# A change to a kernel

A Trainium2 kernel in Tile. Each change is traced through the code before it is run; then its result is given, and at the end why.

## The inputs

From the reference program:

~~~python
kernel_name = 'mk_conv_preact_d2_conv_nchw256_38b39b'
~~~

The reference program's inputs, by name, type and shape:

~~~text
x: float32 [8, 256, 64, 64]
L0_conv_w_qkv: float32 [768, 256]
L0_conv_w_kg: float32 [36, 192]
L0_conv_b_kg: float32 [36]
L0_conv_alpha: float32 []
L0_conv_beta: float32 []
L0_conv_w_proj: float32 [256, 256]
L1_conv_w_off: float32 [27, 256, 3, 3]
L1_conv_b_off: float32 [27]
L1_conv_w: float32 [256, 256, 3, 3]
~~~

## The kernel

This version passes the check below.

~~~python
from contextlib import ExitStack
import numpy as np
import concourse.bass as bass
import concourse.tile as tile
from concourse import mybir
from concourse._compat import with_exitstack
F32 = mybir.dt.float32
I32 = mybir.dt.int32
AF = mybir.ActivationFunctionType
ALU = mybir.AluOpType
AX = mybir.AxisListType
PSUM = bass.MemoryType.PSUM
DRAM = bass.MemoryType.DRAM
P = 128
C = 256
NT = C // P
H = W = 64
L = H * W
WP = W + 2
R = 8
N = R * W
NB = N // P
NC = H // R
KK = 9
HEADS = 4
NOM = 27
ENTRIES = (H + 2) * WP + 1
ES = 2 * C
TJ = 6
TP = R * WP // TJ
T = 8
KT = T + 2
NK = KT * KT
TC = W // T
NH = 2
GROUP = 8
EPS = 1e-5
SLOTS = NC * KK
BLOCKS = SLOTS * NB
SUM_AHEAD = 6
SCALE_AHEAD = SUM_AHEAD + 2
GATHERS = 10
LEAD = SUM_AHEAD + GATHERS
STEPS = 2 * SLOTS
STEPS_AHEAD = 12
STEPS_FIRST = 7 + 1
@with_exitstack
def preact_kernel(ctx: ExitStack, tc: tile.TileContext, a: dict, out: bass.AP):
    nc = tc.nc
    x = a["x"]
    B = x.shape[0]
    const = ctx.enter_context(tc.tile_pool(name="const", bufs=1))
    dram = ctx.enter_context(tc.tile_pool(name="dram", bufs=1, space=DRAM))
    image = const.tile([P, NT, L], F32, tag="x", name="x")
    kept = [dram.tile([P, NT, L], F32, tag=f"x1{i}", name=f"x1{i}") for i in range(2)]
    sources = x.rearrange("b (t p) l -> b p t l", p=P)
    def load_chunk(b, c, queue=nc.sync):
        s = slice(c * N, (c + 1) * N)
        queue.dma_start(image[:, :, s], sources[b][:, :, s])
    def const_tile(name, shape, queue=nc.scalar):
        t = const.tile(shape, F32, tag=name, name=name)
        queue.dma_start(t, a[name])
        return t
    for c in (0, 2, 4, 6, 7):
        load_chunk(0, c)
    gp = ctx.enter_context(tc.tile_pool(name="gp", bufs=GATHERS))
    w_qkv = [gp.tile([96, 4, C], F32, tag="g", name=f"w_qkv{i}") for i in range(2)]
    for i in range(2):
        nc.scalar.dma_start(w_qkv[i], a["w_qkv"][:, 4 * i : 4 * i + 4, :])
    w_kgT = gp.tile([96, 8, KK], F32, tag="g", name="w_kgT")
    nc.scalar.dma_start(w_kgT, a["w_kgT"])
    for c in (1, 3, 5):
        load_chunk(0, c, nc.scalar)
    alpha = const_tile("alpha", [P, 1])
    gmat = const_tile("gmat", [P, P])
    bkg = const_tile("bkg", [P, 1])
    w_qkvT = const_tile("w_qkvT", [P, NT, 3 * C])
    ident = const_tile("ident", [P, P])
    near_k = const_tile("near_k", [P, NK])
    spread = const_tile("spread", [P, NK], nc.sync)
    near = const_tile("near", [NK, T * T], nc.sync)
    turn_y = const_tile("turn_y", [P, 3, KK], nc.sync)
    turn_x = const_tile("turn_x", [P, 3, 3], nc.sync)
    beta = const_tile("beta", [P, 1], nc.sync)
    w_projT = const_tile("w_projT", [P, NT, C], nc.sync)
    w_off = const_tile("w_off", [P, NT, KK, 32], nc.sync)
    b_off = const_tile("b_off", [P, 1], nc.sync)
    base = const_tile("base", [P, NC * NB, 2 * KK], nc.sync)
    eps = const.tile([P, 1], F32, tag="eps", name="eps")
    nc.vector.memset(eps, EPS)
    one = const.tile([P, 1], F32, name="one")
    nc.vector.memset(one, 1.0)
    wts2 = []
    for i in range(2):
        t = const.tile([P, NB, HEADS, 32], F32, tag=f"wts{i}", name=f"wts{i}")
        nc.vector.memset(t, 0.0)
        wts2.append(t)
    xns = [const.tile([P, NT, R + 2, WP], F32, tag=f"xn{i}", name=f"xn{i}") for i in range(3)]
    for t in xns:
        nc.gpsimd.memset(t, 0.0)
    kt = const.tile([P, NT, R + 2, WP], F32, tag="k", name="k")
    vt = const.tile([P, NT, TC, KT, KT], F32, tag="v", name="v")
    nc.gpsimd.memset(kt, 0.0)
    nc.gpsimd.memset(vt, 0.0)
    w_effT = const.tile([P, NT, P // 2], F32, tag="w_effT", name="w_effT")
    nc.vector.memset(w_effT, 0.0)
    zero = gp.tile([P, 4 * C], F32, tag="g", name="zero")[:, :ES]
    nc.vector.memset(zero, 0.0)
    tables = []
    for i in range(min(2, B)):
        t = dram.tile([ENTRIES, ES], F32, tag=f"table{i}", name=f"table{i}")
        tables.append(t)
        nc.sync.dma_start(t[:WP], zero[:WP])
        for o in range(H * WP, ENTRIES, P):
            n = min(P, ENTRIES - o)
            nc.sync.dma_start(t[o : o + n], zero[:n])
    w_conv = const_tile("w_conv", [P, NT, KK, C], nc.sync)
    p1 = ctx.enter_context(tc.tile_pool(name="p1", bufs=1))
    p2 = ctx.enter_context(tc.tile_pool(name="p2", bufs=2))
    wp = ctx.enter_context(tc.tile_pool(name="wp", bufs=4))
    ps_a = ctx.enter_context(tc.tile_pool(name="ps_a", bufs=4, space=PSUM))
    ps_t = ctx.enter_context(tc.tile_pool(name="ps_t", bufs=2, space=PSUM))
    ps_o = ctx.enter_context(tc.tile_pool(name="ps_o", bufs=NT, space=PSUM))
    def psum_a(name):
        return ps_a.tile([P, 512], F32, tag="a", name=name)
    class Norm:
        def __init__(self, stats, name):
            self.name = name
            self.mv = mv = p1.tile([P, NT, 2], F32, tag="mv", name=f"mv_{name}")
            for ct in range(NT):
                nc.vector.bn_aggr(mv[:, ct, :], stats[:, ct].rearrange("p c s -> p (c s)"))
        def means(self):
            mv, name = self.mv, self.name
            ps = psum_a(f"gn_{name}")
            nc.tensor.matmul(ps[:, 0:NT], gmat, mv[:, :, 0], start=True, stop=True)
            self.gn = gn = p2.tile([P, 2, NT], F32, tag="gn", name=f"gn_{name}")
            nc.vector.tensor_copy(gn[:, 0, :], ps[:, 0:NT])
            self.d = d = p1.tile([P, NT], F32, tag="gnd", name=f"gnd_{name}")
            nc.vector.tensor_sub(d, mv[:, :, 0], gn[:, 0, :])
            nc.vector.tensor_mul(d, d, d)
            nc.vector.tensor_add(d, d, mv[:, :, 1])
        def ready(self):
            gn, name = self.gn, self.name
            ps = psum_a(f"gv_{name}")
            nc.tensor.matmul(ps[:, 0:NT], gmat, self.d, start=True, stop=True)
            std = p1.tile([P, NT], F32, tag="gns", name=f"gns_{name}")
            nc.scalar.activation(std, ps[:, 0:NT], AF.Sqrt, bias=eps)
            nc.vector.reciprocal(gn[:, 1, :], std)
            return gn
    def folded():
        ps = psum_a("eff")[:, : NT * HEADS * KK].rearrange(
            "p (c h k) -> p c h k", c=NT, h=HEADS
        )
        for ct in range(NT):
            for h in range(HEADS):
                for i in range(2):
                    nc.tensor.matmul(
                        ps[:, ct, h, :],
                        w_qkv[h // 2][:, 2 * (h % 2) + i, ct * P : (ct + 1) * P],
                        w_kgT[:, 2 * h + i, :],
                        start=(i == 0),
                        stop=(i == 1),
                    )
        return ps
    def fold(ps):
        for ct in range(NT):
            nc.vector.tensor_scalar(
                w_effT[:, ct, 0 : HEADS * KK],
                ps[:, ct].rearrange("p h k -> p (h k)"),
                alpha,
                None,
                ALU.mult,
            )
        nc.vector.tensor_scalar(bkg, bkg, alpha, None, ALU.mult)
    def normed(xt, gn, c, at, above=None, cts=range(NT)):
        xn = xns[at]
        lo, hi = max(0, R * c - 1), min(H, R * c + R + 1)
        if above is not None:
            kept = 2 if c + 1 < NC else 1
            lo += kept
            nc.vector.tensor_scalar(
                xn[:, :, 0:kept, 1 : W + 1],
                xns[above][:, :, R : R + kept, 1 : W + 1],
                one,
                None,
                ALU.mult,
            )
        if c == 0 and 0 in cts:
            nc.vector.memset(xn[:, :, 0, :], 0.0)
        if c == NC - 1 and 0 in cts:
            nc.vector.memset(xn[:, :, R + 1, :], 0.0)
        even = lo + (hi - lo) // 2 * 2
        for a, b in [(lo, even)] + [(even, hi)] * (even < hi):
            o = a - (R * c - 1)
            for ct in cts:
                nc.vector.tensor_scalar(
                    xn[:, ct, o : o + b - a, 1 : W + 1],
                    xt[:, ct, a * W : b * W].rearrange("p (r w) -> p r w", w=W),
                    gn[:, 0, ct : ct + 1],
                    gn[:, 1, ct : ct + 1],
                    ALU.subtract,
                    ALU.mult,
                )
        return xn
    def strided(t, step, n, offset, size):
        ap = [list(d) for d in t.ap]
        return bass.AP(
            tensor=t.tensor, offset=t.offset + offset, ap=[ap[0], [step, n], *ap[1:-1], [1, size]]
        )
    def window(t, ct, k):
        dy, dx = divmod(k, 3)
        if ct is None:
            return t[:, :, dy : dy + R, dx : dx + W]
        return t[:, ct, dy : dy + R, dx : dx + W]
    stats0: dict = {}
    norm0: dict = {}
    def first_stats(b, c):
        if c == 0:
            stats0[b] = p2.tile([P, NT, NC, 6], F32, tag="stats0", name=f"stats0_{b}")
        for ct in range(NT):
            nc.vector.bn_stats(
                stats0[b][:, ct, c, :], image[:, ct, c * N : (c + 1) * N]
            )
        if c == NC - 1:
            norm0[b] = Norm(stats0[b], f"0_{b}")
    class Attention:
        G = NB * HEADS
        def __init__(self, b, c, xn, stats):
            self.c, self.u, self.xn, self.stats = c, f"{b}_{c}", xn, stats
            self.xt, self.b = image, b
        def q(self, m):
            if m == 0:
                self.qt = p1.tile([P, NT, N], F32, tag="q", name=f"q_{self.u}")
            ps = psum_a(f"psq_{self.u}_{m}")
            for ct in range(NT):
                nc.tensor.matmul(
                    ps,
                    w_qkvT[:, ct, m * P : (m + 1) * P],
                    window(self.xn, ct, 4),
                    start=(ct == 0),
                    stop=(ct == NT - 1),
                )
            nc.scalar.copy(
                self.qt[:, m].rearrange("p (t y x) -> p y t x", y=T, x=T),
                ps.rearrange("p (y t x) -> p y t x", y=T, x=T),
            )
        def carry_k(self):
            if self.c + 1 < NC:
                nc.scalar.copy(kt[:, :, 0:2, :], kt[:, :, R : R + 2, :])
        def carry_v(self):
            if self.c + 1 < NC:
                nc.scalar.copy(
                    vt[:, :, :, 0:2, :].rearrange("p c t y x -> p (c t) (y x)"),
                    vt[:, :, :, R : R + 2, :].rearrange("p c t y x -> p (c t) (y x)"),
                )
        def keyed(self, which, m, to):
            for lo, hi in [(0, 2)] * (self.c == 0) + [(2, R + 2)]:
                ps = psum_a(f"ps{'qkv'[which]}_{self.u}_{lo}_{m}")
                o = which * C + m * P
                for ct in range(NT):
                    nc.tensor.matmul(
                        ps[:, : (hi - lo) * W],
                        w_qkvT[:, ct, o : o + P],
                        self.xn[:, ct, lo:hi, 1 : W + 1],
                        start=(ct == 0),
                        stop=(ct == NT - 1),
                    )
                to(lo, hi, ps[:, : (hi - lo) * W].rearrange("p (r w) -> p r w", w=W))
        def k(self, m):
            self.keyed(
                1, m, lambda lo, hi, ps: nc.scalar.copy(kt[:, m, lo:hi, 1 : W + 1], ps)
            )
        def v(self, m):
            def to(lo, hi, ps):
                nc.scalar.copy(
                    vt[:, m, 1 : TC - 1, lo:hi, :], strided(ps, T, TC - 2, T - 1, KT)
                )
                nc.scalar.copy(
                    strided(vt[:, m, 0, lo:hi, :], (TC - 1) * NK - 1, 2, 1, KT - 1),
                    strided(ps, W - KT + 1, 2, 0, KT - 1),
                )
            self.keyed(2, m, to)
        def products(self, jj):
            if jj == 0:
                self.qk = p1.tile([P, NB, NT, 2, NK], F32, tag="qk", name=f"qk_{self.u}")
            qk = self.qk
            self.both = both = [psum_a(f"qk_{self.u}_{jj}_{h}") for h in range(2)]
            for ct in range(NT):
                for j in range(2):
                    for t in range(2):
                        o = 2 * (2 * jj + j) + t
                        for h in range(2):
                            r = slice(64 * h, 64 * h + 64)
                            n = (2 * j + ct) * NK
                            nc.tensor.matmul(
                                both[h][64 * t : 64 * t + 64, n : n + NK],
                                self.qt[r, ct, o * T * T : (o + 1) * T * T],
                                kt[r, ct, :, T * o : T * o + KT],
                                start=True,
                                stop=True,
                            )
            o = 4 * (jj + 1) * T * T
            holds[:] = [self.qt[:, NT - 1, o - 1 : o]]
        def masked(self, jj):
            for h in range(2):
                nc.vector.tensor_mul(
                    self.qk[:, 2 * jj : 2 * jj + 2, :, h, :],
                    self.both[h][:, : 4 * NK].rearrange("p (j c k) -> p j c k", j=2, c=NT),
                    near_k.unsqueeze(1).unsqueeze(1).to_broadcast([P, 2, NT, NK]),
                )
        def logits_1(self):
            G = self.G
            qk = self.qk.rearrange("p j c h (y x) -> p (j c h y) x", x=KT)
            by = p1.tile([P, G * KT, 3], F32, tag="tw", name=f"by_{self.u}")
            nc.vector.tensor_reduce(
                by, qk[:, :, 0:9].rearrange("p g (a x) -> p g x a", x=3), AX.X, ALU.add
            )
            nc.vector.tensor_add(by[:, :, 0], by[:, :, 0], qk[:, :, 9])
            self.by = by.rearrange("p (g y) x -> p g (y x)", y=KT)
        def logits_2(self):
            G, by = self.G, self.by
            self.lt = lt = p1.tile([P, G, KK], F32, tag="lt", name=f"lt_{self.u}")
            nc.vector.tensor_reduce(
                lt, by[:, :, 0:27].rearrange("p g (a k) -> p g k a", k=KK), AX.X, ALU.add
            )
            nc.vector.tensor_add(lt[:, :, 0:3], lt[:, :, 0:3], by[:, :, 27:30])
        def generated(self):
            ps = psum_a(f"gen_{self.u}")
            for ct in range(NT):
                nc.tensor.matmul(
                    ps[64 * ct : 64 * ct + 64, :],
                    w_effT[:, ct],
                    window(self.xn, ct, 4),
                    start=True,
                    stop=True,
                )
            self.gs = gs = p1.tile([P, N], F32, tag="gs", name=f"gs_{self.u}")
            nc.scalar.activation(
                gs.rearrange("p (t y x) -> p y t x", y=T, x=T),
                ps.rearrange("p (y t x) -> p y t x", y=T, x=T),
                AF.Identity,
                bias=bkg,
            )
        def turned(self):
            ps = psum_a(f"gt_{self.u}")
            for j in range(NB):
                nc.tensor.transpose(
                    ps[:, j * P : (j + 1) * P], self.gs[:, j * P : (j + 1) * P], ident
                )
            self.gt = ps
        def summed(self):
            ps, n = self.gt, HEADS * KK
            self.kb = kb = p1.tile([P, self.G, KK], F32, tag="kb", name=f"kb_{self.u}")
            nc.vector.tensor_reduce(
                kb.rearrange("p (j h) k -> p j (h k)", j=NB),
                ps.rearrange("p (j c k) -> p j k c", j=NB, c=NT)[:, :, 0:n],
                AX.X,
                ALU.add,
            )
        def softmax_1(self):
            G, u, lt = self.G, self.u, self.lt
            mx = p1.tile([P, G], F32, tag="mx", name=f"mx_{u}")
            nc.vector.tensor_reduce(mx, lt, AX.X, ALU.max)
            nc.vector.tensor_sub(lt, lt, mx.unsqueeze(2).to_broadcast([P, G, KK]))
            nc.scalar.activation(lt, lt, AF.Exp)
        def softmax_2(self):
            G, e = self.G, self.lt
            sm = p1.tile([P, G], F32, tag="sm", name=f"sm_{self.u}")
            nc.vector.tensor_reduce(sm, e, AX.X, ALU.add)
            nc.vector.reciprocal(sm, sm)
            nc.vector.tensor_mul(e, e, sm.unsqueeze(2).to_broadcast([P, G, KK]))
        def twisted(self):
            G, kb, u = self.G, self.kb, self.u
            tw = p1.tile([P, G, 3, KK], F32, tag="tw", name=f"tw_{u}")
            nc.vector.tensor_mul(
                tw,
                kb.unsqueeze(2).to_broadcast([P, G, 3, KK]),
                turn_y.unsqueeze(1).to_broadcast([P, G, 3, KK]),
            )
            nc.vector.tensor_reduce(
                kb.rearrange("p g (a x) -> p g a x", a=3),
                tw.rearrange("p g a (y x) -> p g a x y", y=3),
                AX.X,
                ALU.add,
            )
            tw = p1.tile([P, G * 3, 3, 3], F32, tag="tw", name=f"tx_{u}")
            nc.vector.tensor_mul(
                tw,
                kb.rearrange("p g (a x) -> p (g a) x", a=3)
                .unsqueeze(2)
                .to_broadcast([P, G * 3, 3, 3]),
                turn_x.unsqueeze(1).to_broadcast([P, G * 3, 3, 3]),
            )
            nc.vector.tensor_reduce(
                kb.rearrange("p g (a c) -> p (g a) c", c=3), tw, AX.X, ALU.add
            )
        def softmax_3(self):
            nc.vector.scalar_tensor_tensor(
                wts2[self.c % 2].rearrange("p j h k -> p (j h) k")[:, :, 0:KK],
                self.lt,
                beta,
                self.kb,
                ALU.mult,
                ALU.add,
            )
        def weights(self):
            ps = psum_a(f"w_{self.u}")
            for j in range(NB):
                nc.tensor.transpose(
                    ps[:, j * P : (j + 1) * P],
                    wts2[self.c % 2][:, j].rearrange("p h k -> p (h k)"),
                    ident,
                )
            self.wsb = p1.tile([P, N], F32, tag="gs", name=f"wsb_{self.u}")
            nc.scalar.copy(self.wsb, ps)
        def spread_weights(self):
            self.wk = []
            for h in range(HEADS):
                ps = psum_a(f"wk_{self.u}_{h}")
                nc.tensor.matmul(
                    ps[:NK],
                    spread[32 * h : 32 * h + KK],
                    self.wsb[32 * h : 32 * h + KK],
                    start=True,
                    stop=True,
                )
                wk = p2.tile([NK, N], F32, tag="wk", name=f"wk_{self.u}_{h}", bufs=HEADS)
                nc.vector.tensor_mul(
                    wk.rearrange("p (t n) -> p t n", n=T * T),
                    ps[:NK].rearrange("p (t n) -> p t n", n=T * T),
                    near.unsqueeze(1).to_broadcast([NK, TC, T * T]),
                )
                self.wk.append(wk)
        def keys(self, i):
            self.vk = p1.tile([NK, TC // NH, C], F32, tag="vk", name=f"vk_{self.u}_{i}")
            for j in range(TC // NH // 2):
                ps = psum_a(f"vk_{self.u}_{i}_{j}")
                for t in range(2):
                    o = TC // NH * i + 2 * j + t
                    for ct in range(NT):
                        nc.tensor.transpose(
                            ps[:NK, t * C + ct * P : t * C + (ct + 1) * P],
                            vt[:, ct, o].rearrange("p y x -> p (y x)"),
                            ident,
                        )
                nc.scalar.copy(
                    self.vk[:, 2 * j : 2 * j + 2, :].rearrange("p t c -> p (t c)"), ps[:NK]
                )
        def weighted(self, i):
            n = N // NH
            if i == 0:
                self.acc = p1.tile([P, NT, N], F32, tag="q", name=f"acc_{self.u}")
            av = psum_a(f"av_{self.u}_{i}").rearrange("p (m n) -> p m n", m=NT)
            for g in range(2):
                for t in range(TC // NH):
                    for h in range(2):
                        o = 64 * (2 * g + h)
                        nc.tensor.matmul(
                            av[64 * h : 64 * h + 64, g, t * T * T : (t + 1) * T * T],
                            self.vk[:, t, o : o + 64],
                            self.wk[2 * g + h][:, i * n + t * T * T : i * n + (t + 1) * T * T],
                            start=True,
                            stop=True,
                        )
            nc.scalar.copy(self.acc[:, :, i * n : (i + 1) * n], av)
            holds[:] = [self.vk[:, TC // NH - 1, C - 1 : C]]
        def project(self, m):
            ps = psum_a(f"proj_{self.u}_{m}")
            for ct in range(NT):
                nc.tensor.matmul(
                    ps,
                    w_projT[:, ct, m * P : (m + 1) * P],
                    self.acc[:, ct].rearrange("p (t y x) -> p y t x", y=T, x=T),
                    start=(ct == 0),
                    stop=(ct == NT - 1),
                )
            return ps
        def add(self, m, ps):
            x1 = self.xt[:, m, self.c * N : (self.c + 1) * N]
            nc.vector.tensor_add(x1, ps, x1)
        def second_stats(self):
            for ct in range(NT):
                nc.vector.bn_stats(
                    self.stats[:, ct, self.c, :],
                    self.xt[:, ct, self.c * N : (self.c + 1) * N],
                )
            if self.b + 1 == B:
                return
            s = slice(self.c * N, (self.c + 1) * N)
            nc.sync.dma_start(kept[self.b % 2][:, :, s], self.xt[:, :, s])
    def attention(b):
        xt = image
        first, only = b == 0, b + 1 == B
        jobs, due[:] = due[:], []
        gn = norm0[b]
        gn.means()
        for job in jobs[:1]:
            job()
        stats = p2.tile([P, NT, NC, 6], F32, tag="stats", name=f"stats1_{b}")
        yield None
        gn = gn.ready()
        yield None
        xn = normed(xt, gn, 0, 2)
        for job in jobs[1:2]:
            job()
        yield None
        d = added = None
        for c in range(NC):
            if c != 1:
                a_ = Attention(b, c, xn, stats)
                a_.q(0)
                if c == 0:
                    for job in jobs[2:3]:
                        job()
                if added:
                    added.second_stats()
                if c in (2, 4, 5, 6, 7) or only and c > 2:
                    yield None
                    if c == 2:
                        for job in jobs[4:5]:
                            job()
                a_.q(1)
                yield None if c in (0, 2) else "quiet"
            else:
                a_ = follows
            ahead_of = c + 1 < NC
            at = 2 * (c % 2)
            a_.k(0)
            if ahead_of:
                xn = normed(xt, gn, c + 1, at, cts=(0,))
            yield None if ahead_of else "quiet"
            a_.k(1)
            if ahead_of:
                normed(xt, gn, c + 1, at, cts=(1,))
            yield None if ahead_of else "quiet"
            if d and not first:
                d.keys(0)
            a_.products(0)
            if c == 0:
                for job in jobs[3:4]:
                    job()
            yield None if c == 0 else "quiet"
            a_.generated()
            a_.masked(0)
            yield None
            a_.products(1)
            a_.turned()
            yield "quiet"
            if d:
                d.weighted(0)
            else:
                a_.v(0)
            a_.masked(1)
            a_.summed()
            yield None
            a_.logits_1()
            a_.carry_k()
            if d:
                d.keys(1)
                d.carry_v()
                yield None
                a_.v(0)
                a_.logits_2()
                a_.softmax_1()
                yield None
                d.weighted(1)
                a_.twisted()
            else:
                a_.v(1)
                a_.logits_2()
                yield None
                a_.softmax_1()
                a_.twisted()
                follows = Attention(b, 1, xn, stats)
                follows.q(0)
            yield None
            if d:
                a_.v(1)
            else:
                follows.q(1)
            a_.softmax_2()
            a_.softmax_3()
            yield None
            if d:
                d.add(0, d.project(0))
                yield None
            a_.weights()
            if only and c == 2:
                yield "quiet"
            if d:
                d.add(1, d.project(1))
                added = d
            yield None
            a_.spread_weights()
            if first:
                a_.keys(0)
            yield None
            d = a_
        if not first:
            d.keys(0)
        added.second_stats()
        yield None
        d.weighted(0)
        yield "quiet"
        d.keys(1)
        yield "quiet"
        d.weighted(1)
        yield "quiet"
        if not first:
            later[0]()
        yield "quiet"
        d.add(0, d.project(0))
        d.add(1, d.project(1))
        d.second_stats()
        gn = Norm(stats, f"1_{b}")
        yield None
        if not first:
            later[1]()
        yield "quiet"
        gn.means()
        yield None
        gn.ready()
        yield gn.gn
    def prepare(b, gn):
        xt = image
        table = tables[b % 2].rearrange("e (k c) -> e k c", k=2)
        def to_table(c, xn):
            for i in range(TJ // 2):
                ps = psum_a(f"ptab_{b}_{c}_{i}").rearrange("p (j e) -> p j e", j=2)
                for j in range(2):
                    o = WP + (2 * i + j) * TP
                    for ct in range(NT):
                        nc.tensor.transpose(
                            ps[:TP, j, ct * P : (ct + 1) * P],
                            xn[:, ct].rearrange("p r w -> p (r w)")[:, o : o + TP],
                            ident,
                        )
                if c % 2:
                    ts = p2.tile([TP, 2, C], F32, tag="wk", name=f"ts_{b}_{c}_{i}", bufs=HEADS)
                else:
                    if i == 0:
                        whole = p1.tile(
                            [TP, TJ // 2, 2, C], F32, tag="qk", name=f"ts_{b}_{c}"
                        )
                    ts = whole[:, i]
                nc.scalar.copy(ts, ps[:TP])
                for q in range(2):
                    e = (R * c + 1 - q) * WP + 2 * i * TP
                    nc.sync.dma_start(
                        table[e : e + 2 * TP, q, :].rearrange("(j p) e -> p j e", p=TP), ts
                    )
        class Offsets:
            def __init__(self, c, xn):
                self.c, self.xn = c, xn
            def part(self, lo, hi):
                if lo == 0:
                    self.ps = psum_a(f"om_{b}_{self.c}")
                for n in range(lo, hi):
                    k, ct = divmod(n, NT)
                    tail = n - (KK * NT - 2)
                    for half in range(1 if tail < 0 else 2):
                        g = n % 4 if tail < 0 else tail + 2 * half
                        cols, ys = slice(0, N), slice(0, R)
                        if tail >= 0:
                            cols = slice(half * N // 2, (half + 1) * N // 2)
                            ys = slice(half * R // 2, (half + 1) * R // 2)
                        nc.tensor.matmul(
                            self.ps[32 * g : 32 * g + 32, cols],
                            w_off[:, ct, k, :],
                            window(self.xn, ct, k)[:, ys],
                            start=(n < 4),
                            stop=(tail >= 0),
                        )
                if hi == KK * NT:
                    self.om = p1.tile([P, N], F32, tag="gs", name=f"om_{b}_{self.c}")
                    nc.scalar.activation(self.om, self.ps, AF.Identity, bias=b_off)
            def first(self):
                self.part(0, 8)
            def rest(self):
                self.part(8, KK * NT)
            def all(self):
                self.part(0, KK * NT)
            def turned(self, at=0):
                c = self.c
                ps = psum_a(f"omt_{b}_{c}")
                for j in range(NB):
                    nc.tensor.transpose(
                        ps[:, j * P : (j + 1) * P], self.om[:, j * P : (j + 1) * P], ident
                    )
                if at == 0:
                    turns[:] = [
                        p2.tile([P, 2 * NB, NOM], F32, tag="omt", name=f"omt_{b}_{c}", bufs=3)
                    ]
                nc.vector.tensor_reduce(
                    turns[0][:, at * NB : (at + 1) * NB],
                    ps.rearrange("p (b g o) -> p b o g", b=NB, g=4)[:, :, 0:NOM],
                    AX.X,
                    ALU.add,
                )
                return turns[0]
            def positions(self):
                positions(self.c, self.turned())
        turns: list = []
        def positions(c, omt, many=1):
            u = f"{b}_{c}"
            n = many * NB
            omt = omt[:, 0:n]
            def small(name, *shape, dt=F32):
                t = p1.tile([P, 2 * NB, *shape], dt, tag=name, name=f"{name}_{u}")
                return t[:, 0:n]
            mk = small("mk", KK)
            nc.scalar.activation(mk, omt[:, :, 18:27], AF.Sigmoid)
            pos = small("pos", 2 * KK)
            nc.vector.tensor_add(pos, omt[:, :, 0:18], base[:, c * NB : c * NB + n, :])
            nc.vector.tensor_scalar(pos, pos, -1.0, float(H), ALU.max, ALU.min)
            pi = small("pi", 2 * KK, dt=I32)
            nc.vector.tensor_copy(pi, pos)
            gt = small("gt", 2 * KK)
            nc.vector.tensor_sub(gt, pos, pi)
            fr = small("fr", KK, 2, 2).rearrange("p b k x y -> p (b k) x y")
            pos2 = pos.rearrange("p b (k d) -> p (b k) d", d=2)
            gt2 = gt.rearrange("p b (k d) -> p (b k) d", d=2)
            nc.vector.scalar_tensor_tensor(
                fr[:, :, :, 1], gt2, 0.0, gt2, ALU.is_lt, ALU.add
            )
            fl = small("fl", 2 * KK)
            fl2 = fl.rearrange("p b (k d) -> p (b k) d", d=2)
            nc.vector.tensor_sub(fl2, pos2, fr[:, :, :, 1])
            nc.vector.tensor_scalar(fr[:, :, :, 0], fr[:, :, :, 1], -1.0, 1.0, ALU.mult, ALU.add)
            nc.vector.tensor_mul(
                fr[:, :, 0, :],
                fr[:, :, 0, :],
                mk.rearrange("p b k -> p (b k)").unsqueeze(2).to_broadcast([P, n * KK, 2]),
            )
            idx = wp.tile([P, 2 * NB, KK], I32, tag="idx", name=f"idx_{u}")[:, 0:n]
            wt = wp.tile([P, 2 * NB, KK, 4], F32, tag="wt", name=f"wt_{u}")[:, 0:n]
            for m in range(many):
                found[b, c + m] = tuple(t[:, m * NB : (m + 1) * NB] for t in (idx, wt))
            nc.vector.tensor_mul(
                wt.rearrange("p b k (x y) -> p (b k) x y", y=2),
                fr[:, :, 0, :].unsqueeze(2).to_broadcast([P, n * KK, 2, 2]),
                fr[:, :, 1, :].unsqueeze(3).to_broadcast([P, n * KK, 2, 2]),
            )
            fi = small("fi", KK).rearrange("p b k -> p (b k)")
            nc.vector.tensor_scalar(
                fi, fl2[:, :, 0], float(WP * ES), float((WP + 1) * ES), ALU.mult, ALU.add
            )
            nc.vector.scalar_tensor_tensor(
                idx.rearrange("p b k -> p (b k)"),
                fl2[:, :, 1],
                float(ES),
                fi,
                ALU.mult,
                ALU.add,
            )
        xn = normed(xt, gn, 0, 0)
        yield
        if b > 0:
            later[2]()
        yield
        if b + 1 == B:
            to_table(0, xn)
            yield
            o = Offsets(0, xn)
            o.all()
            xn = normed(xt, gn, 1, 1, 0)
            yield
            for c in range(1, NC):
                to_table(c, xn)
                if c == 1:
                    o.positions()
                if c + 1 < NC:
                    xn = normed(xt, gn, c + 1, (c + 1) % 3, c % 3)
                if 1 < c < 6:
                    yield
                yield
            done = taken[b]
            for c, h in zip(range(1, NC), (1, 8, 13, 43, 48, 79, 84)):
                while done < STEPS + STEPS_AHEAD + h:
                    yield
                    done += 1
                o = Offsets(c, normed(xt, gn, c, c % 3))
                yield
                o.first()
                yield
                o.rest()
                yield
                o.positions()
                yield
                done += 4
            return
        def next_normed(c):
            xn = normed(xt, gn, c, c % 3, (c - 1) % 3)
            if c == 1:
                load_chunk(b + 1, 0)
            load_chunk(b + 1, c)
            return xn
        o, pairs = None, {}
        def turn(o):
            pairs[o.c // 2] = o.turned(o.c % 2)
        xn = {0: xn}
        def normed_at(c, part):
            for n in {
                (NC - 4, 0): [NC - 3],
                (NC - 4, 1): [NC - 2],
                (NC - 3, 0): [NC - 1],
            }.get((c, part), [c + 1] if part and c < NC - 4 else []):
                xn[n] = next_normed(n)
        for c in range(NC - 2):
            to_table(c, xn[c])
            if o:
                turn(o)
            if c == 2:
                positions(0, pairs[0], 2)
            normed_at(c, 0)
            yield
            o = Offsets(c, xn[c])
            o.all()
            if c > 0:
                first_stats(b + 1, c - 1)
            normed_at(c, 1)
            yield
        to_table(NC - 2, xn[NC - 2])
        six = Offsets(NC - 2, xn[NC - 2])
        first_stats(b + 1, NC - 3)
        yield
        to_table(NC - 1, xn[NC - 1])
        turn(o)
        first_stats(b + 1, NC - 2)
        yield
        six.part(0, 6)
        first_stats(b + 1, NC - 1)
        yield
        six.part(6, 12)
        o = Offsets(NC - 1, xn[NC - 1])
        later[:] = [o.first, o.rest, o.positions]
        due[:] = [
            lambda: six.part(12, KK * NT),
            lambda: turn(six),
            lambda: positions(2, pairs[1], 2),
            lambda: positions(4, pairs[2], 2),
            lambda: positions(6, pairs[3]),
        ]
        yield "quiet"
    found: dict = {}
    later: list = []
    due: list = []
    taken: dict = {}
    def fronts():
        for b in range(B):
            gn = None
            taken[b] = 0
            for got in attention(b):
                gn = got
                taken[b] += 1
                yield got == "quiet"
            for got in prepare(b, gn):
                taken[b] += 1
                yield got == "quiet"
    state: dict = {}
    rows: dict = {}
    sums: dict = {}
    holds: list = []
    marks = const.tile([P, 2], F32, name="marks")
    held, rest = (marks[:, i : i + 1] for i in range(2))
    pause = const.tile([P, 160], F32, name="pause")
    def gather(i):
        if i >= B * BLOCKS:
            return
        b, n = divmod(i, BLOCKS)
        c, k, j = n // NB // KK, n // NB % KK, n % NB
        g = gp.tile([P, 4 * C], F32, tag="g", name=f"g_{i}")
        nc.gpsimd.indirect_dma_start(
            out=g,
            out_offset=None,
            in_=tables[b % 2],
            in_offset=bass.IndirectOffsetOnAxis(ap=found[b, c][0][:, j, k : k + 1], axis=1),
        )
        rows[i] = g
    def scale(i):
        if i >= B * BLOCKS:
            return
        b, n = divmod(i, BLOCKS)
        c, k, j = n // NB // KK, n // NB % KK, n % NB
        s = gp.tile([P, C], F32, tag="s", name=f"s_{i}", bufs=NB + SUM_AHEAD)
        g, w = rows.pop(i), found[b, c][1][:, j, k]
        nc.scalar.activation(s, g[:, 0:C], AF.Copy, scale=w[:, 0:1])
        sums[i] = s, g, w
    def sum_corners(i):
        work = [sums[n] for n in (i, i + 1) if n in sums]
        for q in range(1, 4):
            for s, g, w in work:
                nc.vector.scalar_tensor_tensor(
                    s, g[:, q * C : (q + 1) * C], w[:, q : q + 1], s, ALU.mult, ALU.add
                )
    def ahead(i):
        scale(i + SCALE_AHEAD)
        scale(i + SCALE_AHEAD + 1)
        if state.pop("quiet", False) or i >= (B - 1) * BLOCKS:
            nc.vector.memset(rest, 0.0)
        sum_corners(i + SUM_AHEAD)
    def gathers(i):
        if holds:
            nc.gpsimd.memset(holds.pop(), 0.0)
        last = i >= (B - 1) * BLOCKS
        if last and i % NB == 0:
            nc.gpsimd.tensor_copy(held, state["v", i // NB % SLOTS][:, NT - 1, N - 1 : N])
        for n in range(2):
            gather(i + LEAD + n)
            if last:
                nc.gpsimd.memset(pause, 0.0)
    def transposes(b, n):
        c, k = divmod(n, KK)
        u = f"{b}_{c}_{k}"
        pt = [ps_t.tile([P, NB, P], F32, tag="t", name=f"pt_{u}_{ct}") for ct in range(NT)]
        for j in range(NB):
            s = sums.pop(b * BLOCKS + NB * n + j)[0]
            for ct in range(NT):
                nc.tensor.transpose(pt[ct][:, j, :], s[:, ct * P : (ct + 1) * P], ident)
        v = p2.tile([P, NT, N], F32, tag="vt", name=f"vt_{u}")
        for ct in range(NT):
            nc.scalar.copy(v[:, ct, :], pt[ct].rearrange("p b n -> p (b n)"))
        state["v", n] = v
    def product(b, n, m):
        c, k = divmod(n, KK)
        if k == KK // 2 and m == 0:
            if b + 1 < B:
                r = p1.tile([P, NT, N], F32, tag="r", name=f"r_{b}_{c}")
                nc.sync.dma_start(r, kept[b % 2][:, :, c * N : (c + 1) * N])
                state["r"] = r
        if k == 0:
            state["po"] = state.get("po", [None] * NT)[:]
            if b + 1 == B and c % 2:
                state["po"][m] = psum_a(f"po_{b}_{c}_{m}")
            else:
                state["po"][m] = ps_o.tile([P, 512], F32, tag="o", name=f"po_{b}_{c}_{m}")
        po, v = state["po"], state["v", n]
        if m == NT - 1:
            del state["v", n]
        for ct in range(NT):
            nc.tensor.matmul(
                po[m],
                w_conv[:, ct, k, m * P : (m + 1) * P],
                v[:, ct, :],
                start=(k == 0 and ct == 0),
                stop=(b + 1 < B and k == KK - 1 and ct == NT - 1),
            )
        if b + 1 == B and k == KK - 1:
            x1 = image[:, m, c * N : (c + 1) * N]
            nc.tensor.matmul(po[m], ident, x1, start=False, stop=True)
    def finished(b, c, m):
        if m == 0:
            state["y"] = p1.tile([P, NT, N], F32, tag="y", name=f"y_{b}_{c}")
        nc.scalar.copy(state["y"][:, m], state["po"][m])
    def stored(b, c, m=slice(0, NT)):
        r = state["y"][:, m]
        if b + 1 < B:
            r, y = state["r"][:, m], r
            nc.vector.tensor_add(r, y, r)
        nc.sync.dma_start(
            out[b].rearrange("(t p) l -> p t l", p=P)[:, m, c * N : (c + 1) * N], r
        )
    ordered = {
        mybir.EngineType.PE,
        mybir.EngineType.Activation,
        mybir.EngineType.DVE,
        mybir.EngineType.Pool,
    }
    with tc.manual_schedule(engines=ordered):
        ps = folded()
        for c in (0, 2, 1, 4, 3, 6, 5, 7):
            first_stats(0, c)
        fold(ps)
        steps = fronts()
        for n in range(STEPS):
            next(steps, None)
        for n in range(STEPS_FIRST - 4):
            next(steps, None)
        for i in range(GATHERS):
            gather(i)
        for i in range(0, SUM_AHEAD, 2):
            if i == 0:
                scale(0)
                scale(1)
            scale(i + 2)
            scale(i + 3)
            sum_corners(i)
            gather(i + GATHERS)
            gather(i + GATHERS + 1)
            for n in range(2 if i == 0 else 1):
                next(steps, None)
        done = STEPS + STEPS_FIRST
        last = None
        for n in range(B * SLOTS + 1):
            late, last = last, None
            if n > 0 and n % KK == 0:
                last = divmod(n // KK - 1, NC)
            for m in range(NT):
                if n < B * SLOTS:
                    if m == 0:
                        transposes(*divmod(n, SLOTS))
                    if not last:
                        ahead(NB * n + 2 * m)
                if late and m == 0:
                    stored(*late)
                if n > 0:
                    product(*divmod(n - 1, SLOTS), m)
                if last:
                    finished(*last, m)
                    ahead(NB * n + 2 * m)
                    if n == B * SLOTS:
                        stored(*last, slice(m, m + 1))
                h = NT * n + m + 1
                goal = h * STEPS + min(h, STEPS) * (STEPS_AHEAD - STEPS_FIRST)
                while (done - STEPS - STEPS_FIRST) * STEPS < goal:
                    state["quiet"] = next(steps, True)
                    done += 1
                if n < B * SLOTS:
                    gathers(NB * n + 2 * m)
def _constants():
    p = np.arange(P)
    k = np.arange(KK)
    f = np.float32
    gmat = (p[:, None] // GROUP == p[None] // GROUP).astype(f) / f(GROUP)
    key, at = np.arange(NK), np.arange(T * T)
    ky, kx = key // KT, key % KT
    dy, dx = ky[:, None] - at // T, kx[:, None] - at % T
    near = ((dy >= 0) & (dy <= 2) & (dx >= 0) & (dx <= 2)).astype(f)
    spread = np.zeros((P, NK), f)
    for g in range(HEADS):
        spread[32 * g + ky % 3 * 3 + kx % 3, key] = 1
    a, i = np.arange(3)[:, None], np.arange(3)
    turns = ((i + np.arange(3)[:, None, None] - a) % 3 == 0).astype(f)
    turn_y = np.repeat(turns[p % (T * T) // T % 3], 3, axis=2)
    turn_x = turns[p % T % 3]
    base = np.zeros((P, NC * NB, KK, 2), f)
    base[..., 0] = (2 * np.arange(NC * NB)[None, :, None] + p[:, None, None] // W) + k // 3 - 1
    base[..., 1] = (p[:, None, None] % W) + k % 3 - 1
    return {
        "gmat": gmat,
        "spread": spread,
        "near": near,
        "near_k": np.concatenate([near.T, near.T]),
        "turn_y": turn_y,
        "turn_x": turn_x,
        "base": base.reshape(P, NC * NB, 2 * KK),
        "ident": np.eye(P, dtype=f),
    }
def _laid_out(x, w_qkv, w_kg, b_kg, alpha, beta, w_proj, w_off, b_off, w):
    off = np.zeros((P, NT, KK, 32), np.float32)
    off[..., :NOM] = w_off.reshape(NOM, NT, P, KK).transpose(2, 1, 3, 0)
    boff = np.zeros((P, 1), np.float32)
    boff[:NOM, 0] = b_off
    bkg = np.zeros((P, 1), np.float32)
    bkg[: HEADS * KK, 0] = b_kg.reshape(HEADS * KK)
    return {
        "x": x.reshape(x.shape[0], C, L),
        "w_qkvT": w_qkv.reshape(3 * C, NT, P).transpose(2, 1, 0),
        "w_qkv": w_qkv.reshape(8, 96, C).transpose(1, 0, 2),
        "w_kgT": w_kg.reshape(HEADS, KK, 2, 96).transpose(3, 0, 2, 1).reshape(96, 8, KK),
        "bkg": bkg,
        "alpha": np.broadcast_to(alpha.reshape(1, 1), (P, 1)),
        "beta": np.broadcast_to(beta.reshape(1, 1), (P, 1)),
        "w_projT": w_proj.reshape(C, NT, P).transpose(2, 1, 0),
        "w_off": off,
        "b_off": boff,
        "w_conv": w.reshape(C, NT, P, KK).transpose(2, 1, 3, 0),
    }
def kernel(**inputs):
    import concourse.bacc as _bacc
    from concourse.bass_utils import run_bass_kernel_spmd as _run
    v = {n.split("_conv_")[-1]: np.asarray(t) for n, t in inputs.items()}
    arrays = {f"in_{n}_dram": np.ascontiguousarray(t) for n, t in {**_laid_out(**v), **_constants()}.items()}
    nc = _bacc.Bacc("TRN2", target_bir_lowering=False, num_devices=1)
    args = {
        n[3:-5]: nc.dram_tensor(n, t.shape, mybir.dt.from_np(t.dtype), kind="ExternalInput").ap()
        for n, t in arrays.items()
    }
    b = v["x"].shape[0]
    out = nc.dram_tensor("out_0_dram", (b, C, L), F32, kind="ExternalOutput").ap()
    with tile.TileContext(nc) as tc:
        preact_kernel(tc, args, out)
    r = _run(nc, [arrays], core_ids=[0])
    return r.results[0]["out_0_dram"].reshape(b, C, H, W)
~~~

## The check

Each version is built for the chip and then run in the instruction-level simulator with its race detector on. The run must end, and the outputs must be finite and agree with the reference within bounds. A version can fail by a data race, a semaphore race, a deadlock, NaN or inf, wrong values, a read of memory that it has not written, or a refusal by the build. The simulator fills memory that was never written with NaN and refuses most reads of bytes that still belong to an earlier tile. Tile gives a tile its slot at its first write; tiles of one tag take their slots in the order in which the code first writes them, while other ready work may be reordered; a deadlock over slots is found when the kernel is built.

## Change 1, to the kernel above

~~~diff
--- before.py
+++ after.py
@@ -26,8 +26,6 @@
 NOM = 27
 ENTRIES = (H + 2) * WP + 1
 ES = 2 * C
-TJ = 6
-TP = R * WP // TJ
 T = 8
 KT = T + 2
 NK = KT * KT
@@ -133,7 +131,7 @@
             mv, name = self.mv, self.name
             ps = psum_a(f"gn_{name}")
             nc.tensor.matmul(ps[:, 0:NT], gmat, mv[:, :, 0], start=True, stop=True)
-            self.gn = gn = p2.tile([P, 2, NT], F32, tag="gn", name=f"gn_{name}")
+            self.gn = gn = p2.tile([P, 3, NT], F32, tag="gn", name=f"gn_{name}")
             nc.vector.tensor_copy(gn[:, 0, :], ps[:, 0:NT])
             self.d = d = p1.tile([P, NT], F32, tag="gnd", name=f"gnd_{name}")
             nc.vector.tensor_sub(d, mv[:, :, 0], gn[:, 0, :])
@@ -146,6 +144,9 @@
             std = p1.tile([P, NT], F32, tag="gns", name=f"gns_{name}")
             nc.scalar.activation(std, ps[:, 0:NT], AF.Sqrt, bias=eps)
             nc.vector.reciprocal(gn[:, 1, :], std)
+            nc.vector.scalar_tensor_tensor(
+                gn[:, 2, :], gn[:, 0, :], -1.0, gn[:, 1, :], ALU.mult, ALU.mult
+            )
             return gn
     def folded():
         ps = psum_a("eff")[:, : NT * HEADS * KK].rearrange(
@@ -623,31 +624,50 @@
         yield gn.gn
     def prepare(b, gn):
         xt = image
-        table = tables[b % 2].rearrange("e (k c) -> e k c", k=2)
-        def to_table(c, xn):
-            for i in range(TJ // 2):
+        entries = tables[b % 2][: (H + 2) * WP].rearrange("(r x) e -> r x e", x=WP)
+        zs: dict = {}
+        def flat(c):
+            zs[c] = []
+            for ct in range(NT):
+                z = p2.tile([P, N], F32, tag="wk", name=f"z_{b}_{c}_{ct}", bufs=HEADS)
+                nc.scalar.activation(
+                    z.rearrange("p (i h w) -> p h i w", h=2, w=W),
+                    xt[:, ct, c * N : (c + 1) * N].rearrange("p (h i w) -> p h i w", h=2, w=W),
+                    AF.Identity,
+                    scale=gn[:, 1, ct : ct + 1],
+                    bias=gn[:, 2, ct : ct + 1],
+                )
+                zs[c].append(z)
+        def to_table(c):
+            z = zs.pop(c)
+            tag = ("qk", "vk", "q")[c % 3]
+            ts = p1.tile([P, R // 2, C], F32, tag=tag, name=f"ts_{b}_{c}")
+            for i in range(0, R // 2, 2):
                 ps = psum_a(f"ptab_{b}_{c}_{i}").rearrange("p (j e) -> p j e", j=2)
                 for j in range(2):
-                    o = WP + (2 * i + j) * TP
                     for ct in range(NT):
                         nc.tensor.transpose(
-                            ps[:TP, j, ct * P : (ct + 1) * P],
-                            xn[:, ct].rearrange("p r w -> p (r w)")[:, o : o + TP],
+                            ps[:, j, ct * P : (ct + 1) * P],
+                            z[ct][:, (i + j) * P : (i + j + 1) * P],
                             ident,
                         )
-                if c % 2:
-                    ts = p2.tile([TP, 2, C], F32, tag="wk", name=f"ts_{b}_{c}_{i}", bufs=HEADS)
-                else:
-                    if i == 0:
-                        whole = p1.tile(
-                            [TP, TJ // 2, 2, C], F32, tag="qk", name=f"ts_{b}_{c}"
-                        )
-                    ts = whole[:, i]
-                nc.scalar.copy(ts, ps[:TP])
-                for q in range(2):
-                    e = (R * c + 1 - q) * WP + 2 * i * TP
+                nc.scalar.copy(ts[:, i : i + 2, :], ps)
+            y = R * c
+            for h in range(2):
+                t = ts[W * h : W * h + W]
+                ap = [list(d) for d in t.ap]
+                pairs = bass.AP(
+                    tensor=t.tensor, offset=t.offset, ap=[ap[0], [C, R // 2 - 1], [1, 2 * C]]
+                )
+                o = y + 1 + R // 2 * h
+                nc.sync.dma_start(
+                    entries[o : o + R // 2 - 1, 1 : W + 1].rearrange("r x e -> x r e"), pairs
+                )
+            for r, e, i in [(y + R // 2, 0, R // 2 - 1), (y, C, 0)]:
+                for h in range(2):
                     nc.sync.dma_start(
-                        table[e : e + 2 * TP, q, :].rearrange("(j p) e -> p j e", p=TP), ts
+                        entries[r + R // 2 * h, 1 : W + 1, e : e + C],
+                        ts[W * h : W * h + W, i, :],
                     )
         class Offsets:
             def __init__(self, c, xn):
@@ -754,23 +774,25 @@
                 ALU.add,
             )
         xn = normed(xt, gn, 0, 0)
+        flat(0)
         yield
         if b > 0:
             later[2]()
         yield
         if b + 1 == B:
-            to_table(0, xn)
+            to_table(0)
+            flat(1)
             yield
             o = Offsets(0, xn)
             o.all()
-            xn = normed(xt, gn, 1, 1, 0)
+            flat(2)
             yield
             for c in range(1, NC):
-                to_table(c, xn)
+                to_table(c)
                 if c == 1:
                     o.positions()
-                if c + 1 < NC:
-                    xn = normed(xt, gn, c + 1, (c + 1) % 3, c % 3)
+                if c + 2 < NC:
+                    flat(c + 2)
                 if 1 < c < 6:
                     yield
                 yield
@@ -791,6 +813,7 @@
             return
         def next_normed(c):
             xn = normed(xt, gn, c, c % 3, (c - 1) % 3)
+            flat(c)
             if c == 1:
                 load_chunk(b + 1, 0)
             load_chunk(b + 1, c)
@@ -807,7 +830,7 @@
             }.get((c, part), [c + 1] if part and c < NC - 4 else []):
                 xn[n] = next_normed(n)
         for c in range(NC - 2):
-            to_table(c, xn[c])
+            to_table(c)
             if o:
                 turn(o)
             if c == 2:
@@ -820,11 +843,11 @@
                 first_stats(b + 1, c - 1)
             normed_at(c, 1)
             yield
-        to_table(NC - 2, xn[NC - 2])
+        to_table(NC - 2)
         six = Offsets(NC - 2, xn[NC - 2])
         first_stats(b + 1, NC - 3)
         yield
-        to_table(NC - 1, xn[NC - 1])
+        to_table(NC - 1)
         turn(o)
         first_stats(b + 1, NC - 2)
         yield
~~~

### Trace

1. Hunks in the diff's order.
 - Constants: `TJ` and `TP` go.
 - `means`: the `gn` tile grows from `[P, 2, NT]` to `[P, 3, NT]` (tag "gn", p2).
 - `ready`: a VectorE `scalar_tensor_tensor` fills `gn[:, 2, :]`.
 - `prepare`: `table` becomes `entries`, viewed as rows r, columns x, elements e. New `flat(c)` writes two z tiles (tag "wk", four slots) on ScalarE. `to_table(c)` transposes z into PSUM tag "a", copies to `ts` (tag "qk", "vk" or "q"), and issues six DMAs to DRAM.
 - Last-image path: the `normed` calls for chunks 1 to 7 in the first loop become `flat`.
 - Other images: `next_normed` calls `flat(c)`, and `to_table` loses its `xn` argument.

2. Does anything still use `TJ` or `TP`? Their readers were the old `to_table` lines, all removed. Closed.

3. `gn[:, 2, :]` is mean × -1 × rstd. The same engine writes its operands `gn[:, 0, :]` and `gn[:, 1, :]` earlier, and Tile generates the waits. `flat` computes `scale*x + bias` = rstd·x − mean·rstd, which equals `(x-mean)*rstd` up to rounding. The Trainium skill's ScalarE page gives ACTIVATE as `func(scale * in + bias)` with per-partition pointer operands, so the operands are legal. Closed.

4. Slots of "wk". A z tile is 512 fp32 = 2048 bytes, like the `wk` tile. On the last image: `flat(0)` takes two, then `to_table(0)`, `flat(1)` takes two, and `flat(2)` takes the pair that `to_table(0)` has already read in program order. From there each `flat(c + 2)` follows `to_table(c)`, ending with `flat(7)` after `to_table(5)`.
 On the other images `normed_at` gives `flat(1)` after `to_table(0)`, up to `flat(4)` after `to_table(3)`. At c = 4 come `flat(5)` and `flat(6)`, both after `to_table(4)`, so four are live. At c = 5 `flat(7)` follows `to_table(5)`. There are never more than four, and each release precedes the next need on the ordered engines. No slot cycle here.

5. Does `load_chunk(b + 1, c)` overwrite pixels still needed? `flat(c)` precedes the load in `next_normed`, and chunk 0 is reloaded only at c = 1, after `flat(0)`. Tile orders the DMA behind the read. `normed(c)` with `above` starts at row 8c+1, inside its own chunk, and ends at row 8c+8 of the next chunk. Closed.

6. Spaces of `ts`: 4 × 256 fp32 = 4096 bytes. Tag "qk" already holds 4·2·2·100·4 = 6400, "vk" 4·256·4 = 4096, "q" 2·512·4 = 4096. No growth. PSUM use is `[P, 2, 256]` = 2048 bytes, one bank, with four complete 128×128 transposes. Legal.

7. Pixel order. z index is `i*128 + h*64 + w`, with image row y + 4h + i. Block i transposed puts that pixel on partition 64h + w in `ts[:, i]`. In the old table, entry row r held image row r−1 in half 0 and image row r in half 1.
 The `pairs` source starts at i = 0 with steps of C, count 3, and runs of 2C: blocks (0,1), (1,2), (2,3). Its last element is 2·256 + 512 = 1024, the row's end, so it stays in bounds. Destination rows start at y + 1 + 4h: half 0 is image row y+4h+r and half 1 is the one after. Correct.
 The two single writes: entry row y+4+4h, half 0, from i = 3; and entry row y+4h, half 1, from i = 0. Both correct.
 Partition steps stay in dim 0 of the SBUF side. The source repeats elements, which the Trainium skill's DMA page allows ("A source may repeat"), and destinations are distinct. Closed.

8. Which bytes of the table does a gather read, and who writes the pad columns? Before, a transposed piece was `xn[:, ct].rearrange("p r w -> p (r w)")[:, o : o + TP]`, with TP = 88. Six pieces cover 8 × 66 columns, including columns 0 and 65, which were zero in `xns`. Every entry of rows 1 to 63 was therefore written whole, pads included.
 Now every destination is `1 : W + 1`, columns 1 to 64. Columns 0 and 65 are written by no line of `to_table`.

9. Do the initial zeros cover them? The fill writes `t[:WP]`, which is entry row 0, and `range(H * WP, ENTRIES, P)`, which starts at entry 4224: rows 64 and 65 plus the extra entry. Entry rows 1 to 63, columns 0 and 65, are outside both. The diff leaves these lines as they are. The tables are DRAM tiles, not inputs, so nothing else supplies those bytes. They total 126 entries of 512 fp32 in each table that receives an image.

10. Are those entries reached? `idx` is `fl_y*WP*ES + (WP+1)*ES + fl_x*ES`, so the entry is (fl_y+1)·66 + fl_x + 1. `pos` is clamped to [−1, 64]. The base x is `p % W + k % 3 - 1`, which is −1 for w = 0 and k % 3 = 0, and 64 for w = 63 and k % 3 = 2. A gather takes 4·C = 1024 elements: the entry and the one after it.
 For w = 0, k = 3 in an interior row, an x in [−1, 0) gives fl_x = −1 and column 0. A negative offset at that tap clamps to −1 and gives the same column. At w = 63, k = 5, an x of at least 63 reads columns 64 and 65; a floor of 64 reads column 65 and the next row's column 0. With 64 rows of border pixels and several edge taps each, unwritten entries are read for any ordinary offsets.

11. What follows from that read? The memory holds NaN. `scale` forms `g[:, 0:C] * w[:, 0:1]`, and `sum_corners` adds the other corners. A weight of zero does not help, since 0 × NaN is NaN. The sum goes through the transposes and convolution matmuls. The output is not finite.
 Could the unwritten read be refused first? The whole tile `tables[b % 2]` has been written in part and belongs to no earlier tile, so the stale-tile refusal does not fit. The NaN fill is what shows.

12. Remaining places. The last image's later loop calls `normed(xt, gn, c, c % 3)` without `above`, so it rebuilds chunks 1 to 7 itself and needs none of the removed `normed` results. `Offsets(0, xn)` uses the retained first `normed`. `window` still needs `xns` pads, which stay zero. No race or build refusal was found.

13. Weighing: layout, slots, order and operands hold up. The one fault is certain on every schedule: columns 0 and 65 of entry rows 1 to 63 lost their writer, the initial zero fill skips them, and border taps gather them. The forecast is NaN in the gathered rows and then in the output; a report as a never-written read is the nearest alternative.

Verdict before the run: it produces NaN or inf (chance of passing: 3 in 100).

### Result

The version produced NaN or inf.

~~~text
NonfiniteError: table0_132 has 1024 nan elements, 0.78125% of the runs that the gather moves
~~~

## Trying a fix

Steps 8 to 11 found it: border columns 0 and 65 of `table0` have no writer. In `table0_132`, 1024 NaN elements are 0.78125% of 128 × 1024: one run, or two unwritten entries. The fill must supply these zeros once; `to_table` never overwrites them.

~~~diff
--- before.py
+++ after.py
@@ -110,4 +110,7 @@
         tables.append(t)
         nc.sync.dma_start(t[:WP], zero[:WP])
+        edges = t[WP - 1 : (H + 1) * WP - 1].rearrange("(r x) e -> r x e", x=WP)
+        for q in range(2):
+            nc.sync.dma_start(edges[:, q, :], zero[:H])
         for o in range(H * WP, ENTRIES, P):
             n = min(P, ENTRIES - o)
~~~

The two DMAs write entries 66r + 65 and 66r + 66 for r from 0 to 63, covering both border columns of rows 1 to 63. Entries 65 and 4224 overlap the other fills, all zeros, and Tile orders those writes. The slice ends at 4289 of 4357 entries, and no tile is added. A fault in the pixel layout could still have been hidden by the NaN, but the trace's arithmetic holds there, so a pass is likely. Chance of passing: 90 in 100.

The patched version passed the check.

The pass confirms that the missing border zeros were the fault; the patch, not run on a chip, cures it by two fills and keeps the new layout whole.

"border columns 0 and 65 of `table0` have no writer" is too wide: rows 0, 64 and 65 were zeroed by the existing fills. "one run, or two unwritten entries" fixes only the amount: two half-NaN runs give it too.

## Why change 1 failed

The deciding rule comes from the code: every entry that a gather can address needs a writer, and the pads of entry rows 1 to 63 had only one. The old `to_table` sent whole 66-column rows of `xn`, zero pads included, so the initial fill could skip those rows. On a chip (not run) the failing version's pad entries would hold whatever was in HBM before, and border samples would blend it in instead of zero.

The trace in hindsight. The forecast was right, by the real cause. Steps 8 and 9 decided it: no column 0 or 65 in the new stores, and a fill from entry 4224. Their 126 entries, 88-wide pieces and 4224 recount correctly.

Step 5 is false for the last chunk: "starts at row 8c+1" and "ends at row 8c+8 of the next chunk". There `kept` is 1, so fresh rows run from 56 = 8c to 63 = 8c+7. Its closing still holds. Step 1 places all the replaced `normed` calls in the first loop; the one for chunk 1, `xn = normed(xt, gn, 1, 1, 0)`, stood before it, which changes nothing in the forecast.

Step 10's "any ordinary offsets" rested on offset values not printed; the result settles that pads are reached. The result also settles step 11's doubt about a refusal: NaN was reported, at the gather, ahead of the arithmetic described there. The patched version's pass bears out steps 4 to 7 on slots, order and pixel layout as far as the check reaches, apart from that slip in step 5.

To carry over. When a change narrows a store from padded rows to their interior, list the pad entries the old store filled and check that the initial zero fill, or another line, writes each one that a later read can reach, before that read.
